# A change to a kernel

A Trainium2 kernel in raw Bass. Each change is traced through the code before it is run; then its result is given, and at the end why.

## The inputs

From the reference program:

~~~python
kernel_name = 'mk_seq_preln_d4_jaxref_r8_86aeb6'
~~~

The reference program's inputs, by name, type and shape:

~~~text
L0_attn_x: float32 [8, 256, 128]
L0_attn_Wq: float32 [128, 128]
L0_attn_bq: float32 [128]
L0_attn_Wk: float32 [128, 128]
L0_attn_bk: float32 [128]
L0_attn_Wv: float32 [128, 128]
L0_attn_bv: float32 [128]
L0_attn_Wo: float32 [128, 128]
L0_attn_bo: float32 [128]
L0_ffn_w1: float32 [2048, 128]
L0_ffn_v1: float32 [2048, 128]
L0_ffn_w2: float32 [2048, 128]
L0_ffn_router_w: float32 [8, 128]
L1_attn_Wqkv: float32 [384, 128]
L1_attn_Wproj: float32 [128, 128]
L1_attn_bproj: float32 [128]
L1_ffn_Wqkv: float32 [6, 128, 3072]
L1_ffn_q_scale: float32 [6, 64]
L1_ffn_k_scale: float32 [6, 64]
L1_ffn_Wo: float32 [6, 1024, 128]
L1_ffn_ln_g: float32 [6, 128]
L1_ffn_ln_b: float32 [6, 128]
L1_ffn_W1: float32 [6, 128, 682]
L1_ffn_b1: float32 [6, 682]
L1_ffn_W2: float32 [6, 341, 128]
L1_ffn_b2: float32 [6, 128]
L2_attn_wq: float32 [128, 128]
L2_attn_wk: float32 [128, 128]
L2_attn_wv: float32 [128, 128]
L2_ffn_Wqkv: float32 [6, 128, 3072]
L2_ffn_q_scale: float32 [6, 64]
L2_ffn_k_scale: float32 [6, 64]
L2_ffn_Wo: float32 [6, 1024, 128]
L2_ffn_ln_g: float32 [6, 128]
L2_ffn_ln_b: float32 [6, 128]
L2_ffn_W1: float32 [6, 128, 682]
L2_ffn_b1: float32 [6, 682]
L2_ffn_W2: float32 [6, 341, 128]
L2_ffn_b2: float32 [6, 128]
L3_attn_W_DQ: float32 [64, 8]
L3_attn_W_UQ: float32 [8, 64]
L3_attn_W_DKV: float32 [128, 8]
L3_attn_W_UKV: float32 [16, 128]
L3_attn_W_QR: float32 [64, 8]
L3_attn_W_KR: float32 [64, 8]
L3_attn_W_O: float32 [8, 8]
L3_attn_q_norm_w: float32 [8]
L3_attn_k_norm_w: float32 [8]
L3_ffn_ln1_g: float32 [128]
L3_ffn_ln1_b: float32 [128]
L3_ffn_ln2_g: float32 [128]
L3_ffn_ln2_b: float32 [128]
L3_ffn_wq: float32 [128, 128]
L3_ffn_bq: float32 [128]
L3_ffn_wk: float32 [128, 128]
L3_ffn_bk: float32 [128]
L3_ffn_wv: float32 [128, 128]
L3_ffn_bv: float32 [128]
L3_ffn_wo: float32 [128, 128]
L3_ffn_bo: float32 [128]
L3_ffn_gate_w: float32 [128, 8]
L3_ffn_gate_b: float32 [8]
L3_ffn_w1: float32 [8, 128, 512]
L3_ffn_b1: float32 [8, 512]
L3_ffn_w2: float32 [8, 512, 128]
L3_ffn_b2: float32 [8, 128]
~~~

## The kernel

This version passes the check below. Parts that the changes do not touch are left out, as marked.

~~~python
import concourse.bass as bass
from concourse import mybir
from contextlib import ExitStack
F32 = mybir.dt.float32
I32 = mybir.dt.int32
BF16 = mybir.dt.bfloat16
ALU = mybir.AluOpType
ACT = mybir.ActivationFunctionType
AX = mybir.AxisListType.X
P = 128
B, S, D = 8, 256, 128
HALVES = S // P
# ... lines 13 to 16 left out
DH = 64
INNER = NH * DH
# ... lines 19 to 31 left out
    def __init__(self, eng, sem, turn, per_turn, before=0):
        self.eng, self.sem, self.turn, self.per_turn, self.n = eng, sem, turn, per_turn, 0
        self.before = before
# ... lines 35 to 46 left out
        before = self.turns[stage]
# ... lines 48 to 51 left out
def allocate(nc, ctx):
# ... lines 53 to 77 left out
    c.V = sb("V", [P, HALVES, NH, DH + 1])
# ... lines 79 to 86 left out
    c.raw = sb("raw", [P, 4, 512])
# ... lines 88 to 92 left out
    c.rope = sb("rope", [P, 4, HALVES, 2 * DH])
    c.ropes = sb("ropes", [P, 4, HALVES, DH])
    c.scl = sb("scl", [P, 4, DH])
# ... lines 96 to 101 left out
    c.turnB = sb("turnB", [P, 2, 512])
# ... lines 103 to 113 left out
    c.bank = [ctx.enter_context(nc.psum_tensor(f"bank{i}", [P, 512], F32)) for i in range(8)]
    return c
def setup(nc, sem, c, io):
    loaded, zeroed, built = sem("x_loaded"), sem("consts_zeroed"), sem("consts_built")
    with nc.Block() as block:
# ... lines 119 to 138 left out
        def _(pool):
            pool.wait_ge(zeroed, 1)
            def where(tile, n, keep, base, mult, step, fill):
                return pool.affine_select(out=tile, in_=tile, pattern=[[step, n]], compare_op=keep, fill=fill,
                                          base=base, channel_multiplier=mult)
# ... lines 144 to 160 left out
class Norm:
    def __init__(self, c, src, gain=None, stage="norm", turns=B, bank=6):
        self.c, self.src, self.gain, self.bank = c, src, gain, c.bank[bank]
# ... lines 164 to 170 left out
    def vector(self, v, b, step, turn=None):
        c, turn = self.c, (b if turn is None else turn) + self.before
# ... lines 173 to 181 left out
        for t in range(HALVES):
            last = v.tensor_scalar(c.xn[:, t, :], self.source(b, t), c.mv[:, t, 0:1], c.rstd[:, t:t + 1],
                                   ALU.subtract, ALU.mult)
        last.then_inc(self.xn_ready, 1)
    def pool(self, g, turn):
        c, turn = self.c, turn + self.before
# ... lines 188 to 194 left out
        c, turn = self.c, turn + self.before
# ... lines 196 to 202 left out
        c, turn = self.c, turn + self.before
# ... lines 204 to 209 left out
class Core:
# ... lines 211 to 267 left out
        turn = turn + self.before
# ... lines 269 to 280 left out
        c, H, turn = self.c, self.heads, turn + self.before
# ... lines 282 to 297 left out
        src, dst = c.bank[2 + h % 2], c.probsT[:, h % 2, :]
# ... lines 299 to 305 left out
    def normalise(self, v, turn, group):
        c, n, w = self.c, self.per_ctx, self.width
        v.wait_ge(self.ctx_in_psum, turn * self.n_ctx + group + 1)
        src = c.bank[4 + group % 2][:, 0:HALVES * n * w].rearrange("p (t h w) -> p t h w", t=HALVES, h=n)
# ... lines 310 to 312 left out
        for t in range(HALVES):
            dst = c.ctx[:, t, group * n * (w - 1):(group + 1) * n * (w - 1)].rearrange("p (h w) -> p h w", h=n)
            last = v.tensor_tensor(dst, src[:, t, :, 0:w - 1],
                                   rec[:, t, :].unsqueeze(2).broadcast_to((P, n, w - 1)), ALU.mult)
        last.then_inc(self.ctx_ready, 1)
    def scalar(self, a, turn):
        c, H, turn = self.c, self.heads, turn + self.before
# ... lines 320 to 330 left out
class NarrowHeads:
# ... lines 332 to 378 left out
        c, turn = self.c, turn + self.before
# ... lines 380 to 396 left out
    def pick_q(self, v, turn, h):
        c = self.c
        v.tensor_scalar(c.qT[:, 1 + h % 4, :], c.qT[:, 0, :], c.headcol[:, h:h + 1], None,
                        ALU.mult).then_inc(self.q_alone, 1)
    def vector(self, v, turn, beside):
        c, turn = self.c, turn + self.before
# ... lines 403 to 419 left out
        for t in range(HALVES):
            last = v.tensor_copy(c.ctx[:, t, 0:D].rearrange("p (h d) -> p h d", h=NH),
                                 rec[:, t, :].unsqueeze(2).broadcast_to((P, NH, HD)))
# ... lines 423 to 425 left out
        v.tensor_tensor(c.ctxT[:, 0, :], c.bank[4][:, 0:S], c.ctxT[:, 1, :], ALU.mult).then_inc(self.ctxT_ready, 1)
# ... lines 427 to 435 left out
        c, turn = self.c, turn + self.before
# ... lines 437 to 450 left out
    core = NarrowHeads(c, causal)
# ... lines 452 to 530 left out
def add_rows(v, step, x, b, more, bias=None):
# ... lines 532 to 536 left out
    return v.tensor_tensor(halves, halves, bias.unsqueeze(1).broadcast_to((P, HALVES, D)), ALU.add)
NEWTON_STEPS = 11
def rsqrt(v, step, c, x, y, part=None):
    n = x.shape[-1]
    ints, a, b, y2 = c.ints[:, 0:n], c.newton[:, 0, 0:n], c.newton[:, 1, 0:n], c.newton[:, 2, 0:n]
    if part != 1:
        step.after(v.tensor_scalar(ints, x.bitcast(I32), 1, None, ALU.logical_shift_right))
        step.after(v.tensor_scalar(a.bitcast(I32), ints, -1.0, MAGIC, ALU.mult, ALU.add))
    newton = ((a, b), (b, a), (a, y))
    for src, dst in newton if part is None else (newton[0:1], newton[1:])[part]:
        step.after(v.tensor_tensor(y2, src, src, ALU.mult))
        step.after(v.scalar_tensor_tensor(out=y2, in0=y2, scalar=-0.5, in1=x, op0=ALU.mult, op1=ALU.mult))
        step.after(v.scalar_tensor_tensor(out=dst, in0=y2, scalar=1.5, in1=src, op0=ALU.add, op1=ALU.mult))
def experts(nc, sem, c, name, io, x, gated):
# ... lines 551 to 568 left out
    def over(col):
        return col.unsqueeze(2).broadcast_to((P, HALVES, EXPERTS))
    with nc.Block() as block:
# ... lines 572 to 669 left out
        def _(v):
            v.wait_ge(loaded, all_loaded)
            def hottest(step, src, top_k, dst):
                step.after(v.tensor_reduce(top_k, src, AX, ALU.max))
                step.after(v.tensor_tensor(equal, src, over(top_k), ALU.is_equal))
                step.after(v.scalar_tensor_tensor(out=cand, in0=equal, scalar=-float(EXPERTS), in1=c.iota8[:, :, :],
                                                  op0=ALU.mult, op1=ALU.add))
# ... lines 677 to 679 left out
            def one_row(b, final):
# ... lines 681 to 683 left out
                if gated:
                    step.after(v.tensor_copy(logits, psum))
                    hottest(step, logits, top[:, 0, :], best1)
                    step.after(v.scalar_tensor_tensor(out=rest, in0=best1, scalar=MASKED, in1=logits, op0=ALU.mult,
# ... lines 688 to 691 left out
                    step.after(v.tensor_scalar(top[:, 4, :], top[:, 3, :], 0.5, 0.5, ALU.mult, ALU.add))
                    step.after(v.tensor_scalar(top[:, 5, :], top[:, 3, :], -0.5, 0.5, ALU.mult, ALU.add))
                    step.after(v.tensor_tensor(weight, best1, over(top[:, 4, :]), ALU.mult))
                    step.after(v.tensor_tensor(tmp, best2, over(top[:, 5, :]), ALU.mult))
                    step.after(v.tensor_tensor(weight, weight, tmp, ALU.add))
                    share = weight
                else:
                    step.after(v.tensor_tensor(logits, psum, c.rows[:, 0, 0:EXPERTS].unsqueeze(1)
                                               .broadcast_to((P, HALVES, EXPERTS)), ALU.add))
# ... lines 701 to 705 left out
                def gather(e):
                    v.wait_ge(down_in_psum, b * EXPERTS + e + 1)
                    src = c.bank[4 + e % 2]
                    for t in range(HALVES):
                        part, acc = src[:, t * D:(t + 1) * D], c.ctx[:, t, 0:D]
                        if e == 0:
                            last = v.tensor_scalar(acc, part, share[:, t, e:e + 1], None, ALU.mult)
                        else:
                            last = v.scalar_tensor_tensor(out=acc, in0=part, scalar=share[:, t, e:e + 1], in1=acc,
                                                          op0=ALU.mult, op1=ALU.add)
                    last.then_inc(acc_done, 1)
                    v.wait_ge(acc_done, b * EXPERTS + e + 1)
                for e in range(EXPERTS):
                    if gated:
# ... lines 720 to 722 left out
                        v.tensor_tensor(hidden[:, e % 2, :], c.sq[:, e % 2, :], c.bank[2 * (e % 2) + 1][:, :],
                                        ALU.mult).then_inc(hidden_ready, 1)
# ... lines 725 to 741 left out
def linear_attention(nc, sem, c, name, io, x):
# ... lines 743 to 753 left out
    lowq, lowk = c.turnB[:, 0, 0:S], c.turnB[:, 1, 0:S]
    expq, expk = c.sq[:, 0, 0:S], c.sq[:, 1, 0:S]
    with nc.Block() as block:
# ... lines 757 to 805 left out
        def _(v):
            v.wait_ge(loaded, 64)
            with v.Fori(0, B) as b:
# ... lines 809 to 824 left out
                v.tensor_tensor(c.kvblock[:, 0:D], c.bank[3][:, 0:D], c.headmask[:, :], ALU.mult)
                v.tensor_scalar(c.kvblock[:, D:D + NH], c.headcol[:, :], c.bank[3][:, D:D + 1], None,
                                ALU.mult).then_inc(kv_ready, 1)
# ... lines 828 to 832 left out
                for t in range(HALVES):
                    last = v.tensor_tensor(c.ctx[:, t, 0:D].rearrange("p (h d) -> p h d", h=NH),
                                           num[:, t, 0:D].rearrange("p (h d) -> p h d", h=NH),
                                           den[:, t, :].unsqueeze(2).broadcast_to((P, NH, HD)), ALU.mult)
# ... lines 837 to 840 left out
def rotary_attention(nc, sem, c, name, io, x):
    w = io[name]
    norm = Norm(c, x)
    core = Core(c, 1, causal_blocks(c), lambda h: (c.qT[:, 0, :], c.kT[:, 0, :]),
                lambda h, kt: c.v1[:, kt, 0:D + 1], D + 1, 1, "wide_head")
# ... lines 846 to 849 left out
    with nc.Block() as block:
# ... lines 851 to 888 left out
        def _(v):
            v.wait_ge(loaded, 32)
            with v.Fori(0, B) as b:
# ... lines 892 to 894 left out
                for t in range(HALVES):
                    src = c.bank[t][:, 0:2 * D].rearrange("p (n d) -> p n d", n=2)
                    last = rotate(v, src, c.turnA[:, t, 0:2 * D], c.turnB[:, t, 0:2 * D], 2, D,
                                  c.rope[:, 0, t, :], c.rope[:, 1, t, :])
                step.after(last)
                for t in range(HALVES):
                    last = v.tensor_tensor(c.qk[:, t, 0, 0:2 * D], c.turnA[:, t, 0:2 * D], c.turnB[:, t, 0:2 * D],
# ... lines 902 to 908 left out
def rotate(v, src, straight, crossed, n, width, cos, sin):
# ... lines 910 to 912 left out
    def each(t):
        return t.unsqueeze(1).broadcast_to((P, n, t.shape[-1]))
    v.tensor_tensor(straight, src, each(cos), ALU.mult)
    v.tensor_tensor(crossed[:, :, 0:h], src[:, :, h:width], each(sin[:, 0:h]), ALU.mult)
    return v.tensor_tensor(crossed[:, :, h:width], src[:, :, 0:h], each(sin[:, h:width]), ALU.mult)
def latent_attention(nc, sem, c, name, io, x):
    w = io[name]
    norm = Norm(c, x)
    core = NarrowHeads(c, True)
# ... lines 922 to 929 left out
    with nc.Block() as block:
# ... lines 931 to 936 left out
        def _(pe):
            pe.wait_ge(loaded, 32)
            pe.matmul(c.bank[0][:, 0:D], tiles[0:DH, 0, :], tiles[0:DH, 1, :], start=True, stop=True)
            pe.matmul(c.bank[0][:, D:2 * D], tiles[:, 2, :], tiles[:, 3, :], start=True, stop=True)
            pe.matmul(c.bank[0][:, 2 * D:3 * D], tiles[0:DH, 4, :], tiles[0:DH, 5, :], start=True, stop=True)
# ... lines 942 to 987 left out
        def _(v):
# ... lines 989 to 991 left out
            v.tensor_tensor(tiles[:, 8, :], c.bank[0][:, 3 * D:4 * D], c.headmask[:, :],
                            ALU.mult).then_inc(value_ready, 1)
            v.tensor_tensor(blocks[:, 0:3 * D].rearrange("p (n d) -> p n d", n=3),
                            c.bank[0][:, 0:3 * D].rearrange("p (n d) -> p n d", n=3),
                            c.headmask[:, :].unsqueeze(1).broadcast_to((P, 3, D)), ALU.mult)
            v.wait_ge(value_in_psum, 1)
            v.tensor_tensor(blocks[:, 3 * D:4 * D], c.bank[1][:, 0:D], c.headmask[:, :],
                            ALU.mult).then_inc(blocks_ready, 1)
            norm.vector(v, 0, Steps(v, step_v, 0, LN_STEPS))
            def one_row(b, final):
                step = Steps(v, step_v, b, LN_STEPS + 1 + 1 + NEWTON_STEPS + 2, LN_STEPS)
                v.wait_ge(squared, b + 1)
                for t in range(HALVES):
                    last = v.tensor_reduce(c.ss[:, t, :], c.sq[:, t, 0:2 * D].rearrange("p (h d) -> p h d", d=HD), AX,
                                           ALU.add)
                step.after(last)
                ss = c.ss[:, :, :].rearrange("p t h -> p (t h)")
                step.after(v.tensor_scalar(ss, ss, 1.0 / HD, RMS_EPS, ALU.mult, ALU.add))
                rsqrt(v, step, c, ss, c.rs[:, 0, :, :].rearrange("p t h -> p (t h)"))
                for t in range(HALVES):
                    last = v.tensor_tensor(c.turnA[:, t, 0:2 * D].rearrange("p (h d) -> p h d", d=HD),
                                           c.bank[t][:, 0:2 * D].rearrange("p (h d) -> p h d", d=HD),
                                           c.rs[:, 0, t, :].unsqueeze(2).broadcast_to((P, 2 * NH, HD)), ALU.mult)
                step.after(last)
                for t in range(HALVES):
                    for which in range(2):
                        src = c.turnA[:, t, which * D:(which + 1) * D].rearrange("p (h d) -> p h d", d=HD)
                        dst = qk[:, t, 0] if which == 0 else src
                        last = v.tensor_tensor(dst, src, c.rows[:, 0, which * HD:(which + 1) * HD].unsqueeze(1)
                                               .broadcast_to((P, NH, HD)), ALU.mult)
                step.after(last)
                for t in range(HALVES):
                    v.tensor_tensor(qk[:, t, 1],
                                    c.turnA[:, t, D:2 * D].rearrange("p (h d) -> p h d", d=HD),
                                    c.bank[t][:, 2 * D:3 * D].rearrange("p (h d) -> p h d", d=HD), ALU.add)
                    last = v.tensor_copy(core.spread_values(t),
                                         c.bank[t][:, 3 * D:4 * D].rearrange("p (h d) -> p h d", d=HD))
                last.then_inc(normed, 1)
                core.vector(v, b, lambda: final or norm.vector(v, b + 1, step))
                v.wait_ge(ctx_in_psum, b + 1)
                v.tensor_tensor(x[:, row(b)], x[:, row(b)], c.bank[7][:, 0:S], ALU.add)
                if not final:
                    step.end()
            with v.Fori(0, B - 1) as b:
                one_row(b, False)
            one_row(B - 1, True)
def norm_rows(nc, c):
    (stats_ready, var_ready, rstd_ready), before = c.shared.take("rows", ("stats_ready", "var_ready", "rstd_ready"), 1)
    halves = B * HALVES
    stats = c.turnA[:, 0, 0:6 * halves].rearrange("p (n k) -> p n k", n=halves)
    mv = c.turnA[:, 1, 0:2 * halves].rearrange("p (n k) -> p n k", n=halves)
    with nc.Block() as block:
        @block.gpsimd
        def _(g):
            g.wait_ge(var_ready, before + 1)
            g.tensor_tensor(c.rstd[:, 0:halves], c.vareps[:, 0:halves], c.neg_half[:, 0:halves],
                            ALU.pow).then_inc(rstd_ready, 1)
        @block.vector
        def _(v):
            for n in range(halves):
                last = v.bn_stats(stats[:, n, :], c.X[:, n * D:(n + 1) * D])
            last.then_inc(stats_ready, 1)
            v.wait_ge(stats_ready, 2 * before + 1)
            for n in range(halves):
                last = v.bn_aggr(mv[:, n, :], stats[:, n, :])
            last.then_inc(stats_ready, 1)
            v.wait_ge(stats_ready, 2 * before + 2)
            v.tensor_scalar(c.vareps[:, 0:halves], mv[:, :, 1], LN_EPS, None, ALU.add).then_inc(var_ready, 1)
            v.wait_ge(rstd_ready, before + 1)
            for n in range(halves):
                v.tensor_scalar(c.Y[:, n * D:(n + 1) * D], c.X[:, n * D:(n + 1) * D], mv[:, n, 0:1],
                                c.rstd[:, n:n + 1], ALU.subtract, ALU.mult)
def add_back(nc, c):
    with nc.Block() as block:
        @block.vector
        def _(v):
            v.tensor_tensor(c.X[:, :], c.X[:, :], c.Y[:, :], ALU.add)
QK_CHUNKS = 4
CHUNKS = 3 * INNER // 512
ROTATED = HALVES * QK_CHUNKS
CHUNK_ORDER = [(0, 0), (0, 4), (0, 1), (0, 2), (0, 5), (0, 3), (1, 0), (1, 4), (1, 1), (1, 2), (1, 5), (1, 3)]
QK_ORDER = [x for x in CHUNK_ORDER if x[1] < QK_CHUNKS]
# ... lines 1074 to 1080 stand in the diff
COPY_LAST_SLOT = max(COPY_CTXT_SLOTS)
PE_OUT_SLOT, DVE_OUT_SLOT = 10, 11
PE_QKT_SLOTS = {12: (0, 1), 13: (2, 3), 14: (4, 5), 15: (6, 7)}
COPY_QKT_SLOTS = {12: (0,), 13: (1, 2), 14: (3, 4), 15: (5, 6, 7)}
PREPARE_IN_FF = {2: ((0,), (1,)), 3: ((2,), (3,)), 4: ((4,), (5,)), 5: ((6,), (7, 8)), 6: ((9, 10), (11,)),
                 7: ((12, 13), (14, 15))}
POOL_ROTATE_SLOTS = {2: (0,), 3: (1,), 4: (2, 3), 5: (4,), 6: (5,), 7: (6, 7), 8: (8,)}
POOL_SCALE_SLOT = 10
ATTN_FROM, FF_FROM = 2, B
SPAN = (P, P + WINDOW)
AT = (0, P)
FIRST_KEY = (0, P - WINDOW)
GROUPS_OF_2 = NH // 2
def windowed_transformers(nc, sem, c, name, io):
    w = io[name]
    names = ("attn_weights", "ff_weights", "tables_loaded", "tables_ready", "attn_added", "ff_added", "steps",
             "row_copied", "rowT_in_psum", "xT_ready", "chunk_in_psum", "chunk_copied", "chunk_squared",
             "straight_ready", "chunk_rotated", "sum_ready", "rs_ready", "first_half_scaled", "second_half_scaled",
             "qkT_in_psum",
             "qT_copied", "kT_copied", "scores_ready", "negmax_ready", "probs_ready", "probsT_in_psum",
             "probsT_ready", "ctx_in_psum", "recip_ready", "ctx_ready", "ctxT_in_psum", "ctxT_by_scalar",
             "ctxT_by_vector", "out_in_psum", "shifted_in_psum", "shifted_ready", "kept_ready", "ff_in_psum",
             "gelu_ready", "hidden_ready", "ff_out_in_psum", "ff_steps")
    s = Chip()
    (s.attn_weights, s.ff_weights, tables_loaded, s.tables_ready, s.attn_added, s.ff_added, s.steps,
     s.row_copied, s.rowT_in_psum, s.xT_ready, s.chunk_in_psum, s.chunk_copied, s.chunk_squared,
     s.straight_ready, s.chunk_rotated, s.sum_ready, s.rs_ready, s.first_half_scaled, s.second_half_scaled,
     s.qkT_in_psum,
     s.qT_copied, s.kT_copied, s.scores_ready, s.negmax_ready, s.probs_ready, s.probsT_in_psum,
     s.probsT_ready, s.ctx_in_psum, s.recip_ready, s.ctx_ready, s.ctxT_in_psum, s.ctxT_by_scalar,
     s.ctxT_by_vector, s.out_in_psum, s.shifted_in_psum, s.shifted_ready, s.kept_ready, s.ff_in_psum,
     s.gelu_ready, s.hidden_ready, s.ff_out_in_psum, ff_steps) = [sem(name + "_" + n) for n in names]
    ff_norm = Norm(c, None, (c.cols[:, 0:1], c.cols[:, 1:2]), "window_norm", 0, 4)
    wqkv, wo = c.wA[:, :], c.wB[:, :]
    w1, w2 = c.wC[:, :], c.wD[:, :]
    n_attn, n_ff = 16 * 3, 16 * 3
    vn, tn = HALVES * NH * (DH + 1), 8 * S
    V = (c.V, c.big[:, 0:vn].rearrange("p (t h e) -> p t h e", t=HALVES, h=NH))
    qT = (c.qT, c.big[:, vn:vn + tn].rearrange("p (k s) -> p k s", k=8))
    kT = (c.kT, c.big[:, vn + tn:vn + 2 * tn].rearrange("p (k s) -> p k s", k=8))
    ctx = (c.ctx, c.ctx2)
    at = vn + 2 * tn
    hT = (c.hT, c.big[:, at:at + 3 * S].rearrange("p (k s) -> p k s", k=3))
    at += 3 * S
    sq = (c.sq[:, 0, :], c.sq[:, 1, :], c.big[:, at:at + 512], c.big[:, at + 512:at + 1024])
    blocks = ((0, 0, 0, P, 0, 0), (1, 1, 0, P, P + WINDOW, P), (1, 0, P - WINDOW, WINDOW, P, 2 * P))
    def scale(eng, t, w0, w1):
        n = (w1 - w0) * NH
        both = c.qk[:, t, w0:w1, :].rearrange("p w (h d) -> p (w h) d", d=DH)
        return eng.tensor_tensor(both, both, c.rs[:, 0, t, w0 * NH:w1 * NH].unsqueeze(2).broadcast_to((P, n, DH)),
                                 ALU.mult)
    def part_of(buffer, pp):
        return buffer[:, 2 * pp:2 * pp + 2, :].rearrange("p k s -> p (k s)")
    def pe_scores(pe, turn, j, h):
        if h % 4 == 0:
            pe.wait_ge(s.qT_copied, turn * 4 + h // 4 + 1)
            pe.wait_ge(s.kT_copied, turn * 4 + h // 4 + 1)
        row0 = DH * (h % 2)
        q, k, out = qT[j][row0:row0 + DH, h // 2, :], kT[j][row0:row0 + DH, h // 2, :], c.bank[h % 2]
        pe.matmul(out[:, 0:SPAN[0] + SPAN[1]], c.identb[:, :], c.bands[:, :], start=True, stop=False,
                  skip_group_check=True)
        for t in range(HALVES):
            last = pe.matmul(out[:, AT[t]:AT[t] + SPAN[t]], q[:, t * P:(t + 1) * P],
                             k[:, FIRST_KEY[t]:FIRST_KEY[t] + SPAN[t]], start=False, stop=(t == 1),
                             skip_group_check=True)
        last.then_inc(s.scores_ready, 1)
    def pe_turn_probs(pe, turn, h):
        pe.wait_ge(s.probs_ready, turn * NH + h + 1)
        for (tq, tk, k0, kn, at, to) in blocks:
            last = pe.transpose(c.bank[2 + h % 2][0:kn, to:to + P], c.probs[:, h % 2, at:at + kn], c.ident[:, :])
        last.then_inc(s.probsT_in_psum, 1)
    def pe_weigh(pe, turn, j, h, first):
        group, w = h // 2, DH + 1
        pe.wait_ge(s.probsT_ready, turn * NH + h + 1)
        if h % 2 == 0 and not (first and group < 2):
            pe.wait_ge(s.ctx_ready, turn * GROUPS_OF_2 + group - 1)
        if h == 2 and first:
            pe.wait_ge(s.ff_added, FF_FROM + turn)
        out = c.bank[4 + group % 2]
        for t in range(HALVES):
            mine = [x for x in blocks if x[0] == t]
            o = (t * 2 + h % 2) * w
            for i, (tq, tk, k0, kn, at, to) in enumerate(mine):
                last = pe.matmul(out[:, o:o + w], c.probsT[k0:k0 + kn, h % 2, to:to + P], V[j][k0:k0 + kn, tk, h, :],
                                 start=(i == 0), stop=(i == len(mine) - 1))
        if h % 2 == 1:
            last.then_inc(s.ctx_in_psum, 1)
    def pe_prepare(pe, q, slot, alone=False, start=False):
        if slot == PE_XT_SLOT:
            pe.wait_ge(s.row_copied, q + 1)
            if not alone:
                pe.wait_ge(s.qT_copied, q * 4)
                pe.wait_ge(s.kT_copied, q * 4)
            else:
                pe.wait_ge(s.attn_added, ATTN_FROM + q)
            for t in range(HALVES):
                last = pe.transpose(c.bank[6][:, t * P:(t + 1) * P], c.next_row[:, t, :], c.ident[:, :])
            last.then_inc(s.rowT_in_psum, 1)
        for i in PE_CHUNK_SLOTS.get(slot, ()):
            t, k = CHUNK_ORDER[i]
            if i == 0:
# ... lines 1182 to 1187 stand in the diff
            if i == 0:
                pe.wait_ge(s.first_half_scaled, q + 1)
                pe.wait_ge(s.second_half_scaled, q + 1)
                pe.wait_ge(s.chunk_copied, (q + 1) * len(CHUNK_ORDER))
            elif i >= 2:
                pe.wait_ge((s.qT_copied, s.kT_copied)[i % 2], q * 4 + i // 2)
            which, pp = i % 2, i // 2
            if i == 1 and not start:
                pe.wait_ge(s.attn_added, ATTN_FROM + q - 1)
            for k in range(2):
                for t in range(HALVES):
                    at = (2 * pp + k) * P
                    last = pe.transpose(c.bank[6 + i % 2][:, (2 * k + t) * P:(2 * k + t + 1) * P],
                                        c.qk[:, t, which, at:at + P], c.ident[:, :])
            last.then_inc(s.qkT_in_psum, 1)
    def pe_finish(pe, turn, j, slot, alone=False):
        for i in PE_CTXT_SLOTS.get(slot, ()):
            if i == 0:
# ... lines 1206 to 1211 stand in the diff
                for t in range(HALVES):
                    at = (2 * i + k) * P
                    last = pe.transpose(c.bank[7 - i % 2][:, (2 * k + t) * P:(2 * k + t + 1) * P],
                                        ctx[j][:, t, at:at + P], c.ident[:, :])
            last.then_inc(s.ctxT_in_psum, 1)
        if slot == PE_OUT_SLOT:
            pe.wait_ge(s.ctxT_by_scalar, (turn + 1) * 2)
            pe.wait_ge(s.ctxT_by_vector, (turn + 1) * 2)
            for t in range(HALVES):
                for k in range(8):
                    last = pe.matmul(c.bank[7][:, t * D:(t + 1) * D], c.ctxT[:, k, t * P:(t + 1) * P],
                                     wo[:, k * D:(k + 1) * D], start=(k == 0), stop=(k == 7))
            last.then_inc(s.out_in_psum, 1)
    def pe_window(pe, turn, j, first=False, last=False):
        for h in range(NH):
            pe_turn_probs(pe, turn, h)
            if h + 2 < NH:
                pe_scores(pe, turn, j, h + 2)
            elif not last:
                pe_scores(pe, turn + 1, 1 - j, h + 2 - NH)
            if h >= 1:
                pe_weigh(pe, turn, j, h - 1, first)
            elif not first:
                pe_weigh(pe, turn - 1, 1 - j, NH - 1, False)
            if not first:
                pe_finish(pe, turn - 1, 1 - j, h, last)
            if not last:
                pe_prepare(pe, turn + 1, h, False, first)
        if last:
            pe_weigh(pe, turn, j, NH - 1, False)
            pe_shift(pe, turn - (B - 1), 0)
            for slot in range(NH):
                pe_finish(pe, turn, j, slot, True)
            ff_norm.transpose(pe, turn - (B - 1))
    def pool_prepare(g, q, b, slot):
        if slot == PE_XT_SLOT:
            g.wait_ge(s.ff_added, FF_FROM + q - B + 1)
            g.tensor_tensor(c.next_row[:, :, :].rearrange("p t d -> p (t d)"), c.Y[:, row(b)],
                            c.one[:, 0:1].broadcast_to((P, ROW)), ALU.mult).then_inc(s.row_copied, 1)
        for m in POOL_ROTATE_SLOTS.get(slot, ()):
            if m < ROTATED:
                t, k = QK_ORDER[m]
                g.wait_ge(s.chunk_copied, q * len(CHUNK_ORDER) + CHUNK_ORDER.index((t, k)) + 1)
                if m >= 2:
                    g.wait_ge(s.sum_ready, q * ROTATED + m - 1)
                cos = c.ropes[:, 2 * (k // 2), t, :].unsqueeze(1).broadcast_to((P, 8, DH))
                g.tensor_tensor(c.turnA[:, m % 2, :].rearrange("p (h d) -> p h d", h=8),
                                c.raw[:, m % 4, :].rearrange("p (h d) -> p h d", h=8), cos,
                                ALU.mult).then_inc(s.straight_ready, 1)
            if m >= 1:
                t, k = QK_ORDER[m - 1]
                g.wait_ge(s.straight_ready, q * ROTATED + m)
                g.wait_ge(s.chunk_rotated, q * ROTATED + m)
                g.tensor_tensor(c.qk[:, t, k // 2, (k % 2) * 512:(k % 2) * 512 + 512], c.turnA[:, (m - 1) % 2, :],
                                c.turnB[:, (m - 1) % 2, :], ALU.add).then_inc(s.sum_ready, 1)
        if slot == POOL_SCALE_SLOT:
            g.wait_ge(s.rs_ready, q + 1)
            g.wait_ge(s.sum_ready, (q + 1) * ROTATED)
            scale(g, 0, 0, 2).then_inc(s.first_half_scaled, 1)
    def act_probs(a, turn, h):
        a.wait_ge(s.negmax_ready, turn * NH + h + 1)
        for t in range(HALVES):
            last = a.activation(c.probs[:, h % 2, AT[t]:AT[t] + SPAN[t]], c.bank[h % 2][:, AT[t]:AT[t] + SPAN[t]],
                                ACT.Exp, bias=c.negmax[:, h, t:t + 1])
        last.then_inc(s.probs_ready, 1)
    def act_copy_probs(a, turn, h):
        a.wait_ge(s.probsT_in_psum, turn * NH + h + 1)
        k0, kn, to = blocks[2][2:4] + blocks[2][5:6]
        a.activation(c.probsT[:, h % 2, 0:2 * P], c.bank[2 + h % 2][:, 0:2 * P], ACT.Identity)
        a.activation(c.probsT[k0:k0 + kn, h % 2, to:to + P], c.bank[2 + h % 2][0:kn, to:to + P],
                     ACT.Identity).then_inc(s.probsT_ready, 1)
    def act_copy_chunks(a, q, j, slot):
        for i in ACT_CHUNK_SLOTS.get(slot, ()):
            t, k = CHUNK_ORDER[i]
            a.wait_ge(s.chunk_in_psum, q * len(CHUNK_ORDER) + i + 1)
            src = c.bank[7 - i % 2][:, :]
            if k < QK_CHUNKS:
                m = QK_ORDER.index((t, k))
                if m >= 4:
                    a.wait_ge(s.sum_ready, q * ROTATED + m - 3)
                a.activation(sq[m % 4], src, ACT.Square).then_inc(s.chunk_squared, 1)
                last = a.activation(c.raw[:, m % 4, :], src, ACT.Identity)
            else:
                h0 = 8 * (k - QK_CHUNKS)
                last = a.activation(V[j][:, t, h0:h0 + 8, 0:DH], src.rearrange("p (h d) -> p h d", h=8), ACT.Identity)
            last.then_inc(s.chunk_copied, 1)
    def act_prepare(a, q, j, slot):
        hi = D // 2
        if slot == PE_XT_SLOT:
            a.wait_ge(s.rowT_in_psum, q + 1)
            a.activation(c.next_rowT[0:hi, :], c.bank[6][0:hi, 0:S], ACT.Identity)
            a.activation(c.next_rowT[hi:D, 0:1], c.bank[6][hi:D, 0:1], ACT.Copy, scale=0.0)
            a.activation(c.next_rowT[hi:D, 1:S], c.bank[6][hi:D, 0:S - 1], ACT.Identity).then_inc(s.xT_ready, 1)
        for i in COPY_QKT_SLOTS.get(slot, ()):
            if i % 2 == 0:
                a.wait_ge(s.qkT_in_psum, q * 8 + i + 1)
                a.activation(part_of(qT[j], i // 2), c.bank[6][:, :], ACT.Identity).then_inc(s.qT_copied, 1)
    def act_finish(a, turn, slot):
        for i in COPY_CTXT_SLOTS.get(slot, ()):
            if i % 2 == 0:
                a.wait_ge(s.ctxT_in_psum, turn * 4 + i + 1)
                a.activation(part_of(c.ctxT, i), c.bank[7][:, :], ACT.Identity).then_inc(s.ctxT_by_scalar, 1)
    def act_window(a, turn, j, first=False, last=False):
        for h in range(NH):
            if not last:
                act_copy_chunks(a, turn + 1, 1 - j, h)
            if h + 1 < NH:
                act_probs(a, turn, h + 1)
            elif not last:
                act_probs(a, turn + 1, 0)
            act_copy_probs(a, turn, h)
            if not first:
                act_finish(a, turn - 1, h)
            if not last:
                act_prepare(a, turn + 1, 1 - j, h)
        if last:
            act_shifted(a, turn - (B - 1))
            for slot in range(NH):
                act_finish(a, turn, slot)
            ff_norm.scalar(a, turn - (B - 1))
    def dve_negmax(v, turn, h):
        v.wait_ge(s.scores_ready, turn * NH + h + 1)
        for t in range(HALVES):
            last = v.tensor_reduce(c.negmax[:, h, t:t + 1], c.bank[h % 2][:, AT[t]:AT[t] + SPAN[t]], AX, ALU.max,
                                   negate=True)
        last.then_inc(s.negmax_ready, 1)
    def dve_normalise(v, turn, j, group):
        w = DH + 1
        v.wait_ge(s.ctx_in_psum, turn * GROUPS_OF_2 + group + 1)
        src = c.bank[4 + group % 2][:, 0:4 * w].rearrange("p (n w) -> p n w", n=4)
        rec = c.recip[:, group % 2, 0:4]
        v.reciprocal(rec, src[:, :, w - 1]).then_inc(s.recip_ready, 1)
        v.wait_ge(s.recip_ready, turn * GROUPS_OF_2 + group + 1)
        dst = ctx[j][:, :, 2 * group * DH:(2 * group + 2) * DH].rearrange("p t (h d) -> p t h d", h=2)
        v.tensor_tensor(dst, src[:, :, 0:DH].rearrange("p (t h) d -> p t h d", t=HALVES),
                        rec.rearrange("p (t h) -> p t h", t=HALVES).unsqueeze(3).broadcast_to((P, HALVES, 2, DH)),
                        ALU.mult).then_inc(s.ctx_ready, 1)
    def dve_prepare(v, step, q, j, slot):
        ss, rs = c.ss[:, :, :].rearrange("p t h -> p (t h)"), c.rs[:, 0, :, :].rearrange("p t h -> p (t h)")
        for m in DVE_ROTATE_SLOTS.get(slot, ()):
            t, k = QK_ORDER[m]
            v.wait_ge(s.chunk_squared, q * ROTATED + m + 1)
# ... lines 1354 to 1366 stand in the diff
            step.after(v.tensor_scalar(ss, ss, 1e-24, None, ALU.max))
            rsqrt(v, step, c, ss, rs, 0)
        if slot == DVE_RSQRT_SLOT + 1:
            rsqrt(v, step, c, ss, rs, 1)
            v.memset(c.recip[:, 0, 31:32], 0.0).then_inc(s.rs_ready, 1)
            v.wait_ge(s.sum_ready, (q + 1) * ROTATED)
            scale(v, 1, 0, 1)
        if slot == DVE_RSQRT_SLOT + 2:
            scale(v, 1, 1, 2).then_inc(s.second_half_scaled, 1)
        for i in COPY_QKT_SLOTS.get(slot, ()):
            if i % 2 == 1:
                v.wait_ge(s.qkT_in_psum, q * 8 + i + 1)
                v.tensor_copy(part_of(kT[j], i // 2), c.bank[7][:, :]).then_inc(s.kT_copied, 1)
    def dve_finish(v, turn, b, slot):
        for i in COPY_CTXT_SLOTS.get(slot, ()):
            if i % 2 == 1:
                v.wait_ge(s.ctxT_in_psum, turn * 4 + i + 1)
                v.tensor_copy(part_of(c.ctxT, i), c.bank[6][:, :]).then_inc(s.ctxT_by_vector, 1)
        if slot == DVE_OUT_SLOT:
            v.wait_ge(s.out_in_psum, turn + 1)
            v.tensor_tensor(c.Y[:, row(b)], c.Y[:, row(b)], c.bank[7][:, 0:S], ALU.add).then_inc(s.attn_added, 1)
    def dve_steps(v, q):
        return Steps(v, s.steps, q, 1 + NEWTON_STEPS)
    def dve_window(v, turn, b, j, first=False, last=False):
        step = None if last else dve_steps(v, turn + 1)
        for h in range(NH):
            if h + 1 < NH:
                dve_negmax(v, turn, h + 1)
            elif not last:
                dve_negmax(v, turn + 1, 0)
            if h % 2 == 1 and h >= 3:
                dve_normalise(v, turn, j, (h - 3) // 2)
            elif h == 1 and not first:
                dve_normalise(v, turn - 1, 1 - j, GROUPS_OF_2 - 1)
            if not first:
                dve_finish(v, turn - 1, b - 1, h)
            if not last:
                dve_prepare(v, step, turn + 1, 1 - j, h)
        if last:
            dve_normalise(v, turn, j, GROUPS_OF_2 - 1)
            for slot in range(NH):
                dve_finish(v, turn, b, slot)
                if slot == COPY_LAST_SLOT:
                    dve_ff_norm(v, turn - (B - 1), 0)
        else:
            step.end()
    def beside_ff(step, part):
        return PREPARE_IN_FF[step][part] if step in PREPARE_IN_FF else ()
    def pe_shift(pe, turn, b):
        pe.wait_ge(s.attn_added, ATTN_FROM + turn + 1)
        hi = D // 2
        for t in range(HALVES):
            last = pe.matmul(c.bank[3][:, t * hi:(t + 1) * hi], c.shift[:, :],
                             c.Y[:, bass.ds(b * ROW + t * D + hi, hi)], start=True, stop=(t == 0))
            if t == 1:
                last = pe.matmul(c.bank[3][:, t * hi:(t + 1) * hi], c.carry[:, :],
                                 c.Y[:, bass.ds(b * ROW + hi, hi)], start=False, stop=True)
        last.then_inc(s.shifted_in_psum, 1)
    def pe_ff_out(pe, turn, j):
        pe.wait_ge(s.hidden_ready, (turn + 1) * 3)
        pe.wait_ge(s.ff_added, FF_FROM + turn)
        for t in range(HALVES):
            for k, (at, n) in enumerate(FF_CHUNKS):
                m = n + (k == 2)
                last = pe.matmul(c.bank[5][:, t * D:(t + 1) * D], hT[j][0:m, k, t * P:(t + 1) * P],
                                 w2[0:m, k * D:(k + 1) * D], start=(k == 0), stop=(k == 2))
        last.then_inc(s.ff_out_in_psum, 1)
    def pe_ff_step(pe, turn, b, j, first, last, beside):
        if not last:
            pe_shift(pe, turn + 1, b + 1)
        ff_norm.wait_transposed(pe, turn)
        for k, (at, n) in enumerate(FF_CHUNKS):
            if not first:
                pe.wait_ge(s.hidden_ready, turn * 3 + k - 2)
            for side in range(2):
                done = pe.matmul(c.bank[k][0:n, side * S:(side + 1) * S],
                                 w1[:, side * FF + at:side * FF + at + n], c.xT[:, :], start=True, stop=True)
            done.then_inc(s.ff_in_psum, 1)
        beside(b, 0)
        if not first:
# ... lines 1447 to 1450 left out
    def pool_ff(g, turn, b):
# ... lines 1452 to 1454 left out
        one = c.one[:, 0:1].unsqueeze(1).broadcast_to((P, HALVES, hi))
        g.tensor_tensor(c.xn[:, :, 0:hi], kept, one, ALU.mult).then_inc(s.kept_ready, 1)
# ... lines 1457 to 1483 left out
    def dve_ff_step(v, turn, b, j, first, last, beside):
        if not last:
            dve_ff_norm(v, turn + 1, b + 1)
        for k, (at, n) in enumerate(FF_CHUNKS):
            v.wait_ge(s.gelu_ready, turn * 3 + k + 1)
            v.scalar_tensor_tensor(out=hT[j][0:n, k, :], in0=c.bank[k][0:n, 0:S],
                                   scalar=c.cols[0:n, 2 + k:3 + k],
                                   in1=c.probs[0:n, :, :].rearrange("p a b -> p (a b)")[:, k * S:(k + 1) * S],
                                   op0=ALU.add, op1=ALU.mult).then_inc(s.hidden_ready, 1)
# ... lines 1493 to 1496 left out
    def run(number):
        layer0, layer1 = number * DEPTH, (number + 1) * DEPTH
        with nc.Block() as block:
            @block.sync
            def _(sp):
                sp.dma_start(c.rope[:, :, :, 0:DH], w["rope"]).then_inc(tables_loaded, 16)
# ... lines 1503 to 1586 left out
            def _(v):
# ... lines 1588 to 1594 left out
                def tables(d):
                    v.wait_ge(s.attn_weights, (d + 1) * n_attn)
                    v.tensor_tensor(c.ropes[:, :, :, :], c.rope[:, :, :, 0:DH],
                                    c.scl[:, :, :].unsqueeze(2).broadcast_to((P, 4, HALVES, DH)),
                                    ALU.mult).then_inc(s.tables_ready, 1)
# ... lines 1600 to 1665 left out
def kernel(**inputs):
# ... lines 1667 to 1690 left out
    hd = np.arange(0, DH, 2, dtype=f32)
    inv_freq = (f32(1.0) / np.power(f32(10000.0), hd / f32(DH))).astype(f32)
    tok = np.arange(S, dtype=f32)
    fr = tok[:, None] * inv_freq[None, :]
    cos, sin = np.cos(fr).astype(f32), np.sin(fr).astype(f32)
    base = ((hd + f32(0.4 * DH)) / f32(1.4 * DH)).astype(f32)
# ... lines 1697 to 1700 left out
    for m in (sc * f32(8.0), inv):
        tabs.append(np.concatenate([cos * m, cos * m], 1))
        tabs.append(np.concatenate([-(sin * m), sin * m], 1))
# ... lines 1704 to 1706 left out
    c2, s2 = np.cos(ang).astype(f32), np.sin(ang).astype(f32)
    wide_rope = np.stack([halves(np.concatenate([c2, c2], 1)), halves(np.concatenate([s2, -s2], 1))], 1).astype(f32)
    def windowed(p):
        def swap(x):
            return np.concatenate([x[:, DH // 2:], x[:, :DH // 2]], 1)
# ... lines 1712 to 1763 left out
~~~

## The check

Each version is built for the chip and then run in the instruction-level simulator with its race detector on. The run must end, and the outputs must be finite and agree with the reference within bounds. A version can fail by a data race, a semaphore race, a deadlock, NaN or inf, wrong values, a read of memory that it has not written, or a refusal by the build. The simulator fills memory that was never written with NaN and refuses most reads of bytes that still belong to an earlier tile. The race detector takes semaphore waits and drains, with what follows from them, as order. Queue order serves between TensorE's matmuls and transposes, except in the row-tile case below; on another engine it does not order a compute instruction's write after an earlier compute instruction's read, whatever the distance. It also counts as data races, when nothing orders them, two engines on one PSUM bank and 32-partition quadrant, reads included; two matmuls from different row tiles of one tiling mode into one bank and quadrant; and two Pool instructions in which different Q7 cores both read or both write the same 16 partitions, the cores being counted from each operand's start partition. A wait on an engine's compute instruction covers its earlier compute instructions. Most reads of SBUF or PSUM bytes last written under another tensor's name are refused, padding included.

## Change 1, to the kernel above

~~~diff
--- before.py
+++ after.py
@@ -1074,7 +1074,7 @@
 PE_XT_SLOT, PE_CHUNK_SLOT = 0, 1
 PE_CHUNK_SLOTS = {1 + j // 2: [j - j % 2, j - j % 2 + 1] for j in range(HALVES * CHUNKS)}
 ACT_CHUNK_SLOTS = {1 + k: v for k, v in PE_CHUNK_SLOTS.items()}
-DVE_ROTATE_SLOTS = {3: (0,), 4: (1, 2), 5: (3,), 6: (4,), 7: (5, 6), 8: (7,)}
+DVE_ROTATE_SLOTS = {2: (0,), 3: (1, 2), 4: (3,), 5: (4,), 6: (5, 6), 7: (7,)}
 DVE_RSQRT_SLOT = 9
 PE_CTXT_SLOTS = {7: (0, 1), 8: (2, 3)}
 COPY_CTXT_SLOTS = {8: (0, 1), 9: (2, 3)}
@@ -1182,6 +1182,8 @@
                 pe.wait_ge(s.xT_ready, q + 1)
             if i >= 2:
                 pe.wait_ge(s.chunk_copied, q * len(CHUNK_ORDER) + i - 1)
+                if CHUNK_ORDER[i - 2] in QK_ORDER:
+                    pe.wait_ge(s.chunk_rotated, q * ROTATED + QK_ORDER.index(CHUNK_ORDER[i - 2]) + 1)
             pe.matmul(c.bank[7 - i % 2][:, :], c.next_rowT[:, t * P:(t + 1) * P], wqkv[:, k * 512:(k + 1) * 512], start=True,
                       stop=True).then_inc(s.chunk_in_psum, 1)
         for i in PE_QKT_SLOTS.get(slot, ()):
@@ -1206,6 +1208,7 @@
                 pe.wait_ge(s.ctx_ready, (turn + 1) * GROUPS_OF_2)
                 if not alone:
                     pe.wait_ge(s.chunk_copied, (turn + 3) * len(CHUNK_ORDER))
+                    pe.wait_ge(s.chunk_rotated, (turn + 3) * ROTATED)
             elif i >= 2:
                 pe.wait_ge((s.ctxT_by_scalar, s.ctxT_by_vector)[i % 2], turn * 2 + i // 2)
             for k in range(2):
@@ -1354,13 +1357,12 @@
             v.tensor_reduce(c.ss[:, t, 8 * k:8 * k + 8], sq[m % 4].rearrange("p (h d) -> p h d", h=8), AX, ALU.add)
             if m >= 2:
                 v.wait_ge(s.sum_ready, q * ROTATED + m - 1)
-            v.wait_ge(s.chunk_copied, q * len(CHUNK_ORDER) + CHUNK_ORDER.index((t, k)) + 1)
-            src = c.raw[:, m % 4, :].rearrange("p (h d) -> p h d", h=8)
-            out = c.turnB[:, m % 2, :].rearrange("p (h d) -> p h d", h=8)
-            sin, h2 = c.ropes[:, 2 * (k // 2) + 1, t, :], DH // 2
-            for to, frm in ((0, h2), (h2, 0)):
-                last = v.tensor_tensor(out[:, :, to:to + h2], src[:, :, frm:frm + h2],
-                                       sin[:, to:to + h2].unsqueeze(1).broadcast_to((P, 8, h2)), ALU.mult)
+            i = CHUNK_ORDER.index((t, k))
+            v.wait_ge(s.chunk_copied, q * len(CHUNK_ORDER) + i + 1)
+            turned = c.bank[7 - i % 2][:, :].rearrange("p (h x d) -> p h x d", h=8, x=2)[:, :, ::-1, :]
+            out = c.turnB[:, m % 2, :].rearrange("p (h x d) -> p h x d", h=8, x=2)
+            sin = c.ropes[:, 2 * (k // 2) + 1, t, :].rearrange("p (x d) -> p x d", x=2)
+            last = v.tensor_tensor(out, turned, sin.unsqueeze(1).broadcast_to((P, 8, 2, DH // 2)), ALU.mult)
             last.then_inc(s.chunk_rotated, 1)
         if slot == DVE_RSQRT_SLOT:
             v.wait_ge(s.chunk_rotated, (q + 1) * ROTATED)
~~~

### Trace

1. The hunks, in order.
 - `DVE_ROTATE_SLOTS`: each Vector rotation moves one slot earlier; m=0 goes from slot 3 to 2, m=7 from 8 to 7.
 - `pe_prepare`: for chunk i>=2, an added Tensor wait on `chunk_rotated` when chunk i-2 is a q/k chunk (banks 7 and 6).
 - `pe_finish`: before ctxT transpose 0, an added wait for `chunk_rotated` >= (turn+3)*ROTATED.
 - `dve_prepare`: the crossed product reads PSUM bank 7 - i%2 through a reversed view instead of `c.raw`; two multiplies become one into `c.turnB[:, m % 2, :]`.

2. Constants. q and k together need 4*512 = 2048 columns, so INNER is 1024, NH is 16, CHUNKS 6 and ROTATED 8. `CHUNK_ORDER` positions of m=0..7 are 0, 2, 3, 5, 6, 8, 9, 11; the V chunks are 1, 4, 7, 10. Tensor slots 1..6 hold chunks (0,1)..(10,11); Scalar slots 2..7 hold the same pairs.

3. Is the bank still owned by Scalar when Vector reads it? Scalar does `ACT.Square` then `ACT.Identity` from the bank, and `last.then_inc(s.chunk_copied, 1)` sits on the second. Vector waits `q * len(CHUNK_ORDER) + i + 1`, so both Scalar reads of chunk i are done. Another Scalar read of that bank needs chunk i+2 in PSUM (after chunk 11, the transposes of step 5), which brings in the Tensor wait. For chunk 0 (bank 7), chunk 2 waits `chunk_rotated` >= 8q+1. No Scalar/Vector collision on the bank is left.

4. Can Tensor overwrite a bank under the Vector read? Chunk 2 waits m=0; 4 waits m=1 (value 2); 5 waits m=2 (3); 7 waits m=3 (4); 8 waits m=4 (5); 10 waits m=5 (6); 11 waits m=6 (7). Chunks 3, 6 and 9 follow V chunks, which Vector never reads, and keep the `chunk_copied` wait. m=6 (chunk 9, bank 6) and m=7 (chunk 11, bank 6) are the final reads. The count matches the increment order because Vector raises `chunk_rotated` once per m, in order.

5. What follows chunk 11 in banks 6 and 7? The ctxT transposes at slot 7 use 7 - i%2. In window T, `pe_finish` gets turn T-1 and the preparation is q = T+1, so (turn+3)*8 = (T+2)*8 = (q+1)*8: all eight rotations. With `alone`, nothing is being prepared. The qkT transposes wait `second_half_scaled` and `first_half_scaled`; Vector raises the former after `sum_ready` >= (q+1)*ROTATED, and Pool's last sum waits `chunk_rotated`. Covered.

6. Does the new Tensor-on-Vector dependence make a cycle in the window? First trip, slot 2: Tensor chunk 2 needs Vector m=0 at slot 2. Vector first does `dve_negmax` for head 3, whose scores Tensor issued in slot 1, then needs chunk 0 copied, which is Scalar's first act in slot 2. Scalar's slot 1 needs negmax 2 (Vector slot 1) and probsT 1 (Tensor slot 1). No cycle.

7. Middle trip, slot 6: chunks 10 and 11 need m=5 and m=6, Vector slot 6. Vector needs negmax 7 (scores in Tensor slot 5) and chunks 8 and 9 copied (Tensor slot 5, Scalar slot 6). m=6 needs `sum_ready` 8q+5, that is sums 0..4. Pool makes sum 4 in its iteration m=5, after chunk 8 is copied and m=4 rotated: both earlier. Scalar's copy of m=6 needs only sums 0..2. Slot 6 clears.

8. Last trip, slot 7: Tensor's `pe_finish` stands before any further preparation and needs m=7. Vector slot 7 first does negmax 8 (scores in Tensor slot 6) and normalises group 2 (heads 4 and 5, weighed by Tensor slot 6). m=7 needs chunk 11 copied, first in Scalar slot 7, and sums 0..5; Pool makes sum 5 in iteration 6, after chunk 9 is copied. Under the old table m=7 was in Vector slot 8, whose `dve_finish` waits for the ctxT transposes, so the slot shift is what avoids a cycle here.

9. Beside the feed-forward, slot 2 is in step 3 part 0 on each engine. Could Tensor in part 0 wait for a Vector part 0 that stands behind later Tensor work? The placement lines in `dve_ff_step` are left out. An existing wait tells: in step 7 part 0, Tensor slot 13 waits `kT_copied` 4q+1 for i=3, raised by Vector slot 13, also part 0. So Vector's part 0 already had to be reachable. Scalar's part 0 was likewise waited on by Tensor: chunk 2 in slot 2 waited for Scalar's copy of chunk 0. Vector's hidden products before part 0 need gelu from matmuls issued before `beside(b, 0)`. No printed line closes a loop.

10. Are the values the same? The view `(h x d)` with x=2, d=32 reversed on x gives, at x=0, columns 32..63, and at x=1, columns 0..31. `sin` is split the same way without reversal. That is the old pair (0,h2), (h2,0). The bank is the source from which `raw` was copied by Identity.

11. Operand legality. One PSUM input and one SBUF input: the Trainium skill allows a VectorE instruction at most one tensor input from PSUM. Both start on partition 0. The source runs h step 64, x step -32 and d step 1: three free dimensions; the existing `tables` product with `c.scl` broadcast also has three that do not merge. Elements are 2*8*32 = 512 for input and output. The skill reports VectorE reads with backward steps (in SBUF), so the pattern form exists; the builder's slicing of `::-1` is not in the printed lines. The view stays inside one 2 KiB bank.

12. Buffer reuse. `turnB` slot m%2 keeps the `sum_ready` m-1 wait for m>=2; for m<2 Vector already waited for all sums of the previous q before scaling. `raw` is now read by Pool alone, and Scalar still waits `sum_ready` m-3 before rewriting it. `sq` is reduced before the same rotation. `ropes` is read one slot earlier on Vector, but Pool already read it at slot 2; where `tables` is called is left out.

13. The forecast is a pass. The riskiest access is Vector's read of banks 6 and 7 against Tensor's next write, closed by the two added `chunk_rotated` waits, with the slot shift keeping them reachable. What remains is the unseen feed-forward placement and the reversed slice at build.

Verdict before the run: it passes the check (chance of passing: 82 in 100).

### Result

The version passed the check. It also gave the right result on a Trainium2 chip.

## Why change 1 passed

A near version failed with a data race:

~~~text
PsumBankConflict: PSUM bank conflict (core 0): DVE READ(bank7) and the earlier Activation READ(bank7) both use PSUM bank 7, partitions 0-31, and nothing orders them: the earlier instruction is Activation instruction #537 and engine DVE is only synchronized with Activation instructions through #536.
Prior Instruction I-6112 : ACT Activation out=[dt.float32@raw_set:[[2048, 128], [1, 512]]] in=[dt.float32@bank7_set:[[512, 128], [1, 512]], 0, 1, 0] func=ActivationFunctionType.Identity  update:S[wt_chunk_copied]++1
[cut]
~~~

From that version to this one:

~~~diff
--- before.py
+++ after.py
@@ -1359,5 +1359,5 @@
                 v.wait_ge(s.sum_ready, q * ROTATED + m - 1)
             i = CHUNK_ORDER.index((t, k))
-            v.wait_ge(s.chunk_in_psum, q * len(CHUNK_ORDER) + i + 1)
+            v.wait_ge(s.chunk_copied, q * len(CHUNK_ORDER) + i + 1)
             turned = c.bank[7 - i % 2][:, :].rearrange("p (h x d) -> p h x d", h=8, x=2)[:, :, ::-1, :]
             out = c.turnB[:, m % 2, :].rearrange("p (h x d) -> p h x d", h=8, x=2)
~~~

The place most exposed is Vector's new read of `c.bank[7 - i % 2]`, a bank that Scalar also reads twice per q/k chunk: `ACT.Square`, then `ACT.Identity` into `c.raw`. The line that keeps them apart is `v.wait_ge(s.chunk_copied, q * len(CHUNK_ORDER) + i + 1)`, since `chunk_copied` is raised on the second of those reads.

The near version waited there on `chunk_in_psum`, which only says that Tensor has filled the bank. Its message names the pair: a DVE read of bank 7 against an Activation `Identity` into `raw` that updates `wt_chunk_copied`. Vector was synchronized through Activation #536 and the copy is #537. That fits the earlier wait on `chunk_squared`, which would cover the `Square` just before it (likely; the message does not name #536).

The deciding rule is in the check and in the PSUM page of the Trainium skill: two engines on one bank and quadrant conflict, reads included. The skill reports wrong data and an error status for this on trn2; no chip run of the near version is shown.

Against Tensor's next write, the two added `chunk_rotated` waits hold. Before the change Vector took this operand from `c.raw` in SBUF, so that bank read did not exist.

The trace in hindsight. The forecast was right. Step 3 decided it: it placed `chunk_copied` on the second Scalar read and closed the Scalar/Vector collision, which is exactly what the near version lacked. Steps 4 and 5 closed Tensor's overwrite; the chunk indices, the wait values 2 to 7 and (q+1)*8 recount correctly. Step 13 ranked Tensor's next write as the riskiest access, while the near failure was against Scalar. Steps 9 and 12 rested on left-out lines (the feed-forward placement and the call of `tables`), and step 11 left the builder's handling of `::-1` open. The result settles these: the kernel built, ended without deadlock or race, and the chip gave the right result with the reversed PSUM view.

To carry over. When an engine's operand moves from an SBUF copy to the PSUM bank it was copied from, check that its wait is raised by the other engine's last read of that bank, not by the matmul that filled it, and that the bank's next writer waits for the new reader.
